# A change to a kernel

A Trainium2 kernel in raw Bass. Each change is traced through the code before it is run; then its result is given, and at the end why.

## The inputs

From the reference program:

~~~python
kernel_name = 'mk_xattn_ffn_d2_seqx_r8_87a907'
~~~

The reference program's inputs, by name, type and shape:

~~~text
x: float32 [16, 128, 128]
ctx_1024: float32 [16, 128, 128]
L0_xattn_Wq: float32 [128, 128]
L0_xattn_bq: float32 [128]
L0_xattn_Wk: float32 [128, 128]
L0_xattn_bk: float32 [128]
L0_xattn_Wv: float32 [128, 128]
L0_xattn_bv: float32 [128]
L0_xattn_Wo: float32 [128, 128]
L0_xattn_bo: float32 [128]
L0_ffn_gate_w: float32 [128, 8]
L0_ffn_gate_b: float32 [8]
L0_ffn_w1: float32 [8, 128, 512]
L0_ffn_b1: float32 [8, 512]
L0_ffn_w2: float32 [8, 512, 128]
L0_ffn_b2: float32 [8, 128]
L0_ffn_ws1: float32 [128, 512]
L0_ffn_bs1: float32 [512]
L0_ffn_ws2: float32 [512, 128]
L0_ffn_bs2: float32 [128]
L1_xattn_Wq: float32 [128, 1024]
L1_xattn_Wk: float32 [128, 1024]
L1_xattn_Wv: float32 [128, 1024]
L1_xattn_Wo: float32 [1024, 128]
L1_xattn_bo: float32 [128]
L1_ffn_Wg: float32 [8, 128]
L1_ffn_W1: float32 [8, 352, 128]
L1_ffn_W2: float32 [8, 352, 128]
L1_ffn_W3: float32 [8, 128, 352]
~~~

## The kernel

This version passes the check below. Parts that the changes do not touch are left out, as marked.

~~~python
from contextlib import ExitStack
import numpy as np
import concourse.bass as bass
from concourse import mybir
F32 = mybir.dt.float32
F32R = mybir.dt.float32r
U32 = mybir.dt.uint32
ALU = mybir.AluOpType
ACT = mybir.ActivationFunctionType
AX_X = mybir.AxisListType.X
B, S, D = 16, 128, 128
TOK = B * S
H = 16
HD0, HD1 = 8, 64
INNER1 = H * HD1
E = 8
HID0, HID1 = 512, 352
E0 = E + 1
EPS = 1e-5
GROUP = 512
NG = TOK // GROUP
BPG = GROUP // S
QUADS = H // 4
UNITS = QUADS * BPG
NU = NG * UNITS
AHEAD = 4
SLOTS = 6
SCALE0 = 1.0 / (D / H) ** 0.5
# ... lines 29 to 33 left out
WCOLS = max(WCOLS0, WCOLS1)
WCHUNK = WCOLS // 2
RING = 4
LAG = 3
def span(start, size):
    return slice(start, start + size) if isinstance(start, int) else bass.ds(start, size)
def until(eng, sem, value):
    if not isinstance(value, int) or value > 0:
        eng.wait_ge(sem, value)
def group(g):
    return slice(g * GROUP, (g + 1) * GROUP)
def tile(t):
    return slice(t * 128, (t + 1) * 128)
NORMS = [(2 * l + p, g) for l in range(2)
# ... lines 48 to 53 stand in the diff
              {"stats": 6, "power": 7, "scale": 8, "turn": 9, "copy": 10, "split": 11}]
def norm_at(l, n, stage):
    g, u = divmod(n, UNITS)
    at = []
# ... lines 58 to 91 left out
        self.psum, self.filled, self.read = psum, filled, read
        self.order = []
# ... lines 94 to 100 left out
def build(nc, a, out):
    gate_rows = nc.dram_tensor("gate_rows", [2, E, TOK], F32, kind="Internal").ap()
    with ExitStack() as ctx:
        def sb(name, shape, dt=F32, stack=ctx):
            return stack.enter_context(nc.sbuf_tensor(name, shape, dt))
        def sem(name):
            return ctx.enter_context(nc.semaphore(name))
        bank = [ctx.enter_context(nc.psum_tensor(f"bank{i}", [128, GROUP], F32)) for i in range(8)]
# ... lines 109 to 111 left out
        xt_hi, xt_lo = sb("xt_hi", [128, TOK], F32R), sb("xt_lo", [128, TOK], F32R)
# ... lines 113 to 116 left out
        zeros = sb("zeros", [128, WCHUNK])
# ... lines 118 to 134 left out
        w_hi = [sb(f"w_hi{i}", [128, WCOLS], F32R) for i in range(2)]
        w_lo = [sb(f"w_lo{i}", [128, WCOLS], F32R) for i in range(2)]
# ... lines 137 to 139 left out
        x_in, ct_in = [sem(f"x_in{g}") for g in range(NG)], [sem(f"ct_in{g}") for g in range(NG)]
        const_in, late_in, wo1_in = sem("const_in"), sem("late_in"), sem("wo1_in")
        dve, pool_own = sem("dve"), sem("pool_own")
        ct_split = sem("ct_split")
# ... lines 144 to 150 stand in the diff
        stored, finished = sem("stored"), sem("finished")
        dve_n = [0]
        def seq(ins):
            dve_n[0] += 1
            ins.then_inc(dve, 1)
            return dve_n[0]
        def norm_stats(v, phase, g):
# ... lines 158 to 160 left out
            elif phase == 2:
                v.wait_ge(bank7.read, bank7.done(("y", 0, g)))
            else:
                last = ("O", phase // 2, (g + 1) * BPG - 1)
                turns = layers[phase // 2][0].side_turns(*last[::2])
                v.wait_ge(turns.read, turns.done(last))
# ... lines 167 to 178 left out
        def norm_scale(v, phase, g):
            v.wait_ge(pow_done, NORM_NO[phase, g] + 1)
            for t in range(g * BPG, (g + 1) * BPG):
                ins = v.tensor_scalar(xn[:, tile(t)], x[:, tile(t)], meanvar[:, 2 * t:2 * t + 1],
                                      rstd[:, t:t + 1], ALU.subtract, ALU.mult)
            ins.then_inc(xn_ready, 1)
        def norm_turns(phase, g):
            return bank7 if (phase == 2 and g) or (phase == 3 and g < NG - 1) else bank6
        def norm_turn(pe, phase, g):
# ... lines 188 to 190 left out
            for b in range(BPG):
                ins = pe.transpose(turns.psum[:, tile(b)], xn[:, tile(g * BPG + b)], ident[:, :])
            ins.then_inc(turns.filled, 1)
        def norm_copy(act, phase, g):
            turns = norm_turns(phase, g)
            act.wait_ge(turns.filled, turns.upto(("norm", phase, g)))
            act.activation(xt[:, group(g)], turns.psum[:, :], ACT.Copy).then_inc(turns.read, 1)
        def norm_split(v, phase, g):
            turns = norm_turns(phase, g)
            v.wait_ge(turns.read, turns.done(("norm", phase, g)))
            k = seq(v.tensor_copy(xt_hi[:, group(g)], xt[:, group(g)]))
            v.wait_ge(dve, k)
            v.tensor_tensor(xt_lo[:, group(g)], xt[:, group(g)], xt_hi[:, group(g)].bitcast(F32),
                            ALU.subtract).then_inc(xt_ready, 1)
        def split_context(v, g):
            v.wait_ge(ct_in[g], 16)
            k = seq(v.tensor_copy(ct_hi[:, group(g)], ct[:, group(g)]))
            v.wait_ge(dve, k)
            v.tensor_tensor(ct_lo[:, group(g)], ct[:, group(g)], ct_hi[:, group(g)].bitcast(F32),
                            ALU.subtract).then_inc(ct_split, 1)
        def add_bias(p, phase, g):
            p.wait_ge(xn_ready, NORM_NO[phase, g] + 1)
            xv = x[:, group(g)].rearrange("p (b d) -> p b d", b=BPG)
            bb = bo[phase // 2][:, :].rearrange("p (o d) -> p o d", o=1).to_broadcast([128, BPG, D])
            p.tensor_tensor(xv, xv, bb, ALU.add).then_inc(bo_added, 1)
        def y_turn(pe, l, g):
            X = layers[l][1]
            pe.wait_ge(X.y_added, NG * (X.n - 2) + g + 1)
            until(pe, bank7.read, bank7.before(("y", l, g)))
            for b in range(BPG):
                ins = pe.transpose(bank[7][:, tile(b)], y[:, tile(g * BPG + b)], ident[:, :])
            ins.then_inc(bank7.filled, 1)
        def y_add(v, l, g):
            v.wait_ge(bank7.filled, bank7.upto(("y", l, g)))
            v.tensor_tensor(x[:, group(g)], bank[7][:, :], x[:, group(g)], ALU.add).then_inc(bank7.read, 1)
        def logits_tensor(pe, r):
            l, t0, nt = ROUTES[r]
            last = 2 * l + 1, (t0 + nt) // BPG - 1
            turns = norm_turns(*last)
            pe.wait_ge(turns.read, turns.done(("norm",) + last))
            until(pe, bank7.read, bank7.before(("logits", r)))
            for i in range(nt):
                ins = pe.matmul(bank[7][:, i * E:(i + 1) * E], xt[:, tile(t0 + i)], gw[l][:, :], start=True, stop=True)
            ins.then_inc(bank7.filled, 1)
        def rows_tensor(pe, r):
# ... lines 236 to 238 left out
            pe.transpose(bank[7][0:E * nt, 0:128], combine[:, 0:E * nt], ident[:, :]).then_inc(bank7.filled, 1)
        route_k = {}
        def route_vector(v, r, step):
# ... lines 242 to 249 left out
            if step == 1:
                v.wait_ge(bank7.read, bank7.done(("logits", r)))
            elif step:
                v.wait_ge(dve, route_k[0])
            if step == 0:
                v.wait_ge(bank7.filled, bank7.upto(("logits", r)))
                ps = bank[7][:, 0:nt * E].rearrange("p (t e) -> p t e", e=E)
                if l == 0:
                    bias = gb[:, :].rearrange("p (o e) -> p o e", o=1).to_broadcast([128, nt, E])
                    v.tensor_tensor(lg, ps, bias, ALU.add).then_inc(bank7.read, 1)
                else:
                    v.tensor_copy(lg, ps).then_inc(bank7.read, 1)
# ... lines 262 to 296 left out
        def rows_vector(v, r):
# ... lines 298 to 300 left out
            v.tensor_copy(combine_t[0:E * nt, :], bank[7][0:E * nt, 0:128]).then_inc(bank7.read, 1)
# ... lines 302 to 304 left out
        def route_sync(sp, r):
            l, t0, nt = ROUTES[r]
            sp.wait_ge(bank7.read, bank7.done(("rows", r)))
# ... lines 308 to 311 left out
        class Attention:
            def __init__(self, l, stack):
                self.l = l
                n = f"{l}"
                s = lambda name: sem(name + n)
                self.w_loaded = s("w_loaded")
                self.scored, self.maxed, self.exped = s("scored"), s("maxed"), s("exped")
# ... lines 319 to 321 left out
                self.cleared = s("cleared")
                self.keys_v, self.keys_p, self.keys_high = s("keys_v"), s("keys_p"), s("keys_high")
                b_ = lambda name, shape, dt=F32: sb(name + n, shape, dt, stack)
# ... lines 325 to 345 stand in the diff
                self.side_at = side_jobs(l)
                self.out_per = 4 if l == 0 else 2
            def early_sides(self, n):
                early = self.l == 0 or n % UNITS == 0 or len(self.side_at[n]) > 1
                return [job for job in self.side_at[n] if job[0] == "V" and early]
# ... lines 351 to 360 left out
            def side_turns(self, name, item):
                spare = name == "V" and item < BPG or name == "O" and item >= BPG * (NG - 1)
# ... lines 363 to 369 left out
        def three(pe, ps, w_hi, w_lo, m_hi, m_lo):
            pe.matmul(ps, w_lo, m_hi, start=True, stop=False)
            pe.matmul(ps, w_hi, m_lo, start=False, stop=False)
            return pe.matmul(ps, w_hi, m_hi, start=False, stop=True)
# ... lines 374 to 388 left out
        def keys_low(v, A, block, job):
            turns = A.qk_turns(block, job)
            v.wait_ge(A.keys_high, 4 * block + job + 1)
            v.tensor_tensor(by_batch(A.k_lo[block % 2], job), turns.psum[:, :].rearrange("p (b s) -> p b s", b=BPG),
                            by_batch(A.k_hi[block % 2], job).bitcast(F32), ALU.subtract).then_inc(turns.read, 1)
        def att_tensor(pe, A):
            l = A.l
            def qk_job(block, job):
# ... lines 397 to 404 left out
                else:
                    pe.wait_ge(bank6.read, bank6.done(("norm", 0, g)))
                pe.matmul(turns.psum[:, :], A.w[w][:, :], (xt if w == "q" else ct)[:, group(g)],
                          start=True, stop=True).then_inc(turns.filled, 1)
            def side_job(name, item):
# ... lines 410 to 412 left out
                if name == "V" and l == 0:
                    t = item
                    pe.wait_ge(ct_in[t // BPG], 16)
                    ins = pe.matmul(side_ps, ct[:, t * S:(t + 1) * S], A.w["v"][:, :], start=True, stop=True)
                elif name == "V":
# ... lines 418 to 420 left out
                    for k in range(2):
                        c = tile(g * BPG + b + k)
                        ins = three(pe, side_ps[:, k * 256:(k + 1) * 256], ct_hi[:, c], ct_lo[:, c], wv_hi[:, w], wv_lo[:, w])
                else:
                    g, b = divmod(item, BPG)
                    pe.wait_ge(A.out_copied, (g + 1) * UNITS // A.out_per - (1 if l and b < 2 else 0))
                    parts = QUADS if l == 0 else 8
                    for i in range(parts):
                        at = A.ot_slot(g, i) * GROUP
                        ins = pe.matmul(side_ps, A.ot[:, at + b * S:at + (b + 1) * S],
                                        A.wo[:, i * D:(i + 1) * D], start=(i == 0), stop=(i == parts - 1))
                ins.then_inc(turns.filled, 1)
            def score(n):
# ... lines 434 to 442 left out
                else:
                    turns = A.qk_turns(block, 3)
                    pe.wait_ge(turns.read, turns.done(("qk", l, block, 3)))
                    pe.wait_ge(xt_ready, SPLIT_NO[2, g] + 1)
                until(pe, A.exped, n - 1)
                keys = slice(b * 512, (b + 1) * 512)
                if l == 0:
                    ins = pe.matmul(ps[:, :], A.q[g % 2][:, tile(b)], A.k[block % 2][:, keys], start=True, stop=True)
                else:
                    t, k_hi, k_lo = tile(g * BPG + b), A.k_hi[block % 2], A.k_lo[block % 2]
                    ins = three(pe, ps[:, :], xt_hi[:, t], xt_lo[:, t], k_hi[:, keys], k_lo[:, keys])
                ins.then_inc(A.scored, 1)
            def turn(n):
                pe.wait_ge(A.normed, n + 1)
                if n < 2:
                    spare = (bank2, bank3)[n]
                    pe.wait_ge(spare.read, len(spare.order))
                if n > 1:
                    pe.wait_ge(*A.copied(n - 2))
                for j in range(4):
                    ins = pe.transpose(bank[2 + n % 2][:, j * 128:(j + 1) * 128],
                                       A.p[n % SLOTS][:, j * 128:(j + 1) * 128], ident[:, :])
                ins.then_inc(A.turned, 1)
            def weigh(n):
# ... lines 467 to 476 left out
                pe.wait_ge(turns.read, turns.done(("V", l, v_item)))
                pt = A.pt[n % 2]
                for j in range(4):
                    if l == 0:
                        at = (b * H + 4 * quad + j) * 32
                        ins = pe.matmul(ps[32 * j:32 * j + 32, b * 128:(b + 1) * 128], A.v[:, at:at + 32],
                                        pt[:, j * 128:(j + 1) * 128], start=True, stop=True)
                    else:
# ... lines 485 to 487 left out
                        ins = pe.matmul(ps[64 * half:64 * half + 64, col:col + 128],
                                        A.v[block % 2][:, at:at + 64],
                                        pt[:, j * 128:(j + 1) * 128], start=True, stop=True)
                ins.then_inc(A.weighed, 1)
            if l == 0:
                pe.wait_ge(A.w_loaded, 16 * A.n_loads)
            else:
                pe.wait_ge(wo1_in, 16)
                pe.wait_ge(aw_split, 2)
                pe.wait_ge(bank6.read, bank6.done(("head", H - 1)))
                pe.wait_ge(layers[0][1].hi_done, layers[0][1].per * E0)
# ... lines 499 to 516 left out
            if l:
                pe.wait_ge(layers[0][1].y_added, NG * (E0 - 1))
            for n in range(NU + 2):
                if n + 4 < NU:
                    score(n + 4)
                if n < NU:
                    turn(n)
                    for job in A.qk_at(n):
                        qk_job(*job)
# ... lines 526 to 531 stand in the diff
                    for job in A.late_sides(n):
                        side_job(*job)
                for item in norm_at(l, n, "turn"):
                    norm_turn(pe, *item)
# ... lines 536 to 544 left out
        def att_scalar(act, A):
            l = A.l
            def exps(n):
# ... lines 548 to 550 left out
                for j in range(4):
                    col = (n % SLOTS) * 4 + j
                    ins = act.activation(A.p[n % SLOTS][:, j * 128:(j + 1) * 128],
                                         bank[n % 2][:, j * 128:(j + 1) * 128], ACT.Exp,
                                         bias=negmax[:, col:col + 1], scale=1.0, accum_out=total[:, col:col + 1])
                ins.then_inc(A.exped, 1)
            def copy_out(n):
                act.wait_ge(A.turned, n + 1)
                until(act, A.weighed, n - 1)
                act.activation(A.pt[n % 2][:, :], bank[2 + n % 2][:, :], ACT.Copy).then_inc(A.turned_a, 1)
            def qk_copy(block, job):
# ... lines 562 to 564 left out
                g, turns, w = block // QUADS, A.qk_turns(block, job), "kq"[job]
                act.wait_ge(turns.filled, turns.upto(("qk", l, block, job)))
                out_, bias, scale = ((A.q, A.bq_scaled, SCALE0) if w == "q" else (A.all_k, A.bias["k"], 1.0))
                until(act, A.scored, UNITS * (g - 1))
# ... lines 569 to 579 stand in the diff
                    qk_copy(1, job)
                if job == 0:
                    exps(1)
            exps(2)
            for n in range(NU + 1):
# ... lines 585 to 587 left out
                if n + 3 < NU:
# ... lines 589 to 591 left out
                        qk_copy(*job)
                for item in norm_at(l, n, "copy"):
                    norm_copy(act, *item)
                if n and (l or (n - 1) % 2 == 0):
# ... lines 596 to 605 stand in the diff
                until(p, A.scored, BPG * (block - 1))
                kk = A.k[block % 2][:, :].rearrange("p (b h s) -> p b h s", b=BPG, h=4)[:, :, j, :]
                ins = p.tensor_tensor(kk, A.all_k[g % 2][:, :].rearrange("p (b s) -> p b s", b=BPG),
                                      masks[:, 4 * quad + j:4 * quad + j + 1].rearrange("p (b s) -> p b s", b=1)
                                      .to_broadcast([128, BPG, S]), ALU.mult)
                if j == 3:
                    ins.then_inc(A.keys_p, 1)
            if l == 0:
# ... lines 614 to 620 stand in the diff
                pr = A.p[n % SLOTS][:, :].rearrange("p (h s) -> p h s", h=4)
                p.tensor_tensor(pr, pr, rtotal[:, s:s + 4].rearrange("p (h o) -> p h o", o=1).to_broadcast([128, 4, 128]),
# ... lines 623 to 628 stand in the diff
                    add_bias(p, *item)
                if 8 <= n < 8 + 8 * 4 and n % 4 == 0:
                    e, piece = divmod((n - 8) // 4, 4)
                    split_weights(p, layers[l][1], e, e, piece // 2, piece % 2)
        def att_vector(v, A):
# ... lines 634 to 640 left out
            def invert(n):
                v.wait_ge(A.exped, n + 1)
# ... lines 643 to 645 left out
            def copy_out(n):
                v.wait_ge(A.turned, n + 1)
                until(v, A.weighed, n - 1)
                v.tensor_copy(A.pt[n % 2][:, :], bank[2 + n % 2][:, :]).then_inc(A.turned_v, 1)
            def out_copy(chunk):
# ... lines 651 to 657 left out
                if l == 0:
                    v.tensor_copy(A.ot[:, group(A.ot_slot(g, c))], ps[:, :]).then_inc(A.out_copied, 1)
# ... lines 660 to 664 left out
            def head_keys(block, j):
                g, quad = divmod(block, QUADS)
                v.wait_ge(bank6.read, bank6.done(("qk", 0, QUADS * g, 0)))
                until(v, A.scored, BPG * (block - 1))
                kk = A.k[block % 2][:, :].rearrange("p (b h s) -> p b h s", b=BPG, h=4)[:, :, j, :]
                ins = v.tensor_scalar(kk, A.all_k[g % 2][:, :].rearrange("p (b s) -> p b s", b=BPG),
                                      masks[:, 4 * quad + j:4 * quad + j + 1], None, ALU.mult)
                if j == 1:
                    ins.then_inc(A.keys_v, 1)
            def side(name, item):
# ... lines 675 to 677 left out
                if name == "V" and l == 0:
                    b = item % BPG
                    until(v, A.weighed, UNITS * (item // BPG) - BPG + b + 1 if item >= BPG else 0)
                    if item < BPG:
                        v.wait_ge(A.cleared, 1)
                    vv = A.v[:, b * 512:(b + 1) * 512].rearrange("p (h c) -> p h c", h=H)[:, :, 0:HD0]
                    v.tensor_tensor(vv, side_ps.rearrange("p (h c) -> p h c", h=H),
                                    A.bv[:, :].rearrange("p (h c) -> p h c", h=H), ALU.add).then_inc(turns.read, 1)
                elif name == "V":
                    block, b = divmod(item, BPG)
                    until(v, A.weighed, item + 1 - 8 + 1)
                    v.tensor_copy(A.v[block % 2][:, b * 256:(b + 2) * 256], side_ps).then_inc(turns.read, 1)
                else:
                    t = item
                    xs = x[:, t * D:(t + 1) * D]
                    v.wait_ge(bo_added, NG * l + t // BPG + 1)
                    v.tensor_tensor(xs, side_ps, xs, ALU.add).then_inc(turns.read, 1)
# ... lines 695 to 711 left out
            for n in range(NU + 3):
# ... lines 713 to 730 left out
                if "rows_copy" in steps:
                    rows_vector(v, r)
                if 0 in steps:
# ... lines 734 to 741 stand in the diff
                    if item[0]:
                        norm_split(v, *item)
                for item in norm_at(l, n, "stats"):
# ... lines 745 to 747 left out
                for step in steps:
                    if isinstance(step, int) and step:
                        route_vector(v, r, step)
            for job in A.side_at[NU]:
                side(*job)
        class Experts:
            def __init__(self, l, stack):
                self.l = l
                n = f"_x{l}"
                s = lambda name: sem(name + n)
# ... lines 758 to 763 stand in the diff
                self.at = {w: k * hid for k, w in enumerate(names)}
# ... lines 765 to 774 stand in the diff
                self.route = 0 if l == 0 else NG
                self.logits_at, self.rows_at = (5, 13) if l == 0 else (6, 10)
# ... lines 777 to 783 stand in the diff
                self.gate_part_in = [s(f"gate_part{g}_in") for g in range(NG)]
                self.h_ps, self.acted, self.multiplied = s("h_ps"), s("acted"), s("multiplied")
                self.hi_done, self.lo_done, self.h_used = s("hi_done"), s("lo_done"), s("h_used")
                self.y_added, self.y_read = s("y_added"), s("y_read")
            def heads_at(self, first, j):
                return {14 + 2 * i: i for i in range(H // 2)}.get(j) if first and self.l == 0 else None
            def keys_at(self, last, j):
                return {2: 0, 4: 1, 6: 2, 9: 3}.get(j) if last and self.l == 0 else None
            def w(self, halves, i, name, cols, rows=128):
                return halves[i][0:rows, self.at[name] + cols.start:self.at[name] + cols.stop]
# ... lines 794 to 809 left out
        def ffn_sync(sp, X):
            def body(pair, n):
                for i in range(n):
                    s = 2 * pair + i
                    load_weights(sp, X, s)
                    if X.l == 0:
                        sp.wait_ge(X.hi_done, X.per * (s - 1))
# ... lines 817 to 834 left out
        def split_weights(p, X, e, i, chunk, low):
            c = slice(chunk * X.cols // 2, (chunk + 1) * X.cols // 2)
            if not low:
# ... lines 838 to 840 left out
                p.tensor_tensor(w_hi[i][:, c], w_raw[:, c], zeros[:, 0:X.cols // 2], ALU.add).then_inc(X.rounded, 1)
                return
            p.wait_ge(X.rounded, 2 * e + chunk + 1)
            p.tensor_tensor(w_lo[i][:, c], w_raw[:, c], w_hi[i][:, c].bitcast(F32), ALU.subtract).then_inc(X.raw_split, 1)
        def ffn_pool(p, X):
# ... lines 846 to 855 left out
            body((X.n - 1) // 2, 2 - X.n % 2)
            if X.l == 0:
                p.wait_ge(aw_in, 48)
# ... lines 859 to 865 stand in the diff
        def head_weights_tensor(pe, X, i):
            pe.wait_ge(aw_in, 48)
            for k, turns in enumerate((bank7, bank6)):
                rows = slice(HD1 * k, HD1 * (k + 1))
                until(pe, turns.read, turns.before(("head", 2 * i + k)))
                pe.matmul(turns.psum[:, 0:D], X.aw_raw["k"][rows, tile(i)], X.aw_raw["q"][rows, tile(i)],
                          start=True, stop=True).then_inc(turns.filled, 1)
        def head_weights_vector(v, i):
            for k, turns in enumerate((bank7, bank6)):
                c = tile(2 * i + k)
                v.wait_ge(turns.filled, turns.upto(("head", 2 * i + k)))
                done = seq(v.tensor_scalar(wkq_hi[:, c], turns.psum[:, 0:D], SCALE1, None, ALU.mult))
                v.wait_ge(dve, done)
# ... lines 879 to 907 stand in the diff
                width = X.width(hb)
                unit = j // X.nb
                ps = bank[4 + unit % 2]
                if hb == 0:
                    until(pe, X.y_read, ubase + unit - 1)
                pe.wait_ge(X.hi_done, base + j + 1)
                pe.wait_ge(X.lo_done, base + j + 1)
                wc = slice(hb * 128, (hb + 1) * 128)
                hi, lo = X.w(w_hi, i, "out", wc, width), X.w(w_lo, i, "out", wc, width)
                hh, hl = X.h_hi[j % RING][0:width, :], X.h_lo[j % RING][0:width, :]
                pe.matmul(ps[:, :], lo, hh, start=(hb == 0), stop=False)
                pe.matmul(ps[:, :], hi, hl, start=False, stop=False)
                pe.matmul(ps[:, :], hi, hh, start=False, stop=(hb == X.nb - 1)).then_inc(X.h_used, 1)
            def body(pair, n):
                e0 = 2 * pair
# ... lines 923 to 929 stand in the diff
                        norm_turn(pe, 2 * X.l + 1, NG - 1)
                    if first and j == X.logits_at:
                        logits_tensor(pe, X.route)
                    if first and j == X.rows_at:
                        rows_tensor(pe, X.route)
                    if X.heads_at(first, j) is not None:
                        head_weights_tensor(pe, X, X.heads_at(first, j))
# ... lines 937 to 949 left out
        def ffn_scalar(act, X):
            def body(pair, n):
                e0 = 2 * pair
                base = X.per * e0
                first, last = isinstance(pair, int) and pair == 0, isinstance(pair, int) and pair > 0
                for j in range(n * X.per):
                    if first and j == 4:
# ... lines 957 to 964 stand in the diff
                    act.wait_ge(X.h_ps, base + j + 1)
                    if X.l == 0:
                        bias = b1[j // X.per][:, hb:hb + 1]
                        if j % X.per == 0:
                            act.wait_ge(X.bias_in[j // X.per], pair * 16 + 16)
                        until(act, X.lo_done, base + j - 3)
                        act.activation(X.h[r][:, :], bank[r][:, :], ACT.Gelu, bias=bias).then_inc(X.acted, 1)
                        until(act, X.h_used, base + j - 3)
                        act.activation(X.h_hi[r][:, :], bank[r][:, :], ACT.Gelu, bias=bias).then_inc(X.hi_done, 1)
                        continue
                    until(act, X.multiplied, base + j - 3)
                    act.activation(X.act[r][0:width, :], bank[2 * (j % 2)][0:width, :], ACT.Silu).then_inc(X.acted, 1)
                    if not (isinstance(e0, int) and e0 == 0 and j == 0):
                        high(base, j - 1)
            def high(base, j):
                width, r = X.width(j % X.nb), j % RING
                act.wait_ge(X.multiplied, base + j + 1)
# ... lines 982 to 988 stand in the diff
            def low(base, j):
                width, r = X.width(j % X.nb), j % RING
                v.wait_ge(X.hi_done, base + j + 1)
                until(v, X.h_used, base + j - 3)
                v.tensor_tensor(X.h_lo[r][0:width, :], X.h[r][0:width, :], X.h_hi[r][0:width, :].bitcast(F32),
                                ALU.subtract).then_inc(X.lo_done, 1)
            def gather(p, j):
                e0, base, ubase = 2 * p, 2 * X.per * p, 2 * NG * p
                unit = j // X.nb
                tg = unit % NG
# ... lines 999 to 1001 left out
                v.wait_ge(X.h_used, base + j + 1)
                ps = bank[4 + unit % 2]
                if isinstance(e, int) and e == 0:
                    if X.l == 0:
                        v.tensor_scalar(y[:, m], ps[:, :], b2[:, 0:1], None, ALU.add).then_inc(X.y_read, 1)
                    else:
                        v.wait_ge(X.gate_part_in[tg], 16)
                        v.tensor_tensor(y[:, m], ps[:, :], X.gate[0][:, m], ALU.mult).then_inc(X.y_read, 1)
                    return
                if X.l == 0 and isinstance(e, int) and e == 1:
                    v.wait_ge(X.gate_part_in[tg], 16)
# ... lines 1013 to 1016 left out
                if X.l == 0:
                    v.scalar_tensor_tensor(out=X.weighted[:, :], in0=ps[:, :], scalar=b2[:, span(e, 1)], in1=gate,
                                           op0=ALU.add, op1=ALU.mult).then_inc(X.y_read, 1)
                else:
                    v.tensor_tensor(X.weighted[:, :], ps[:, :], gate, ALU.mult).then_inc(X.y_read, 1)
                v.wait_ge(X.y_read, ubase + unit + 1)
                v.tensor_tensor(y[:, m], y[:, m], X.weighted[:, :], ALU.add).then_inc(X.y_added, 1)
            def body(p, n):
                base = 2 * X.per * p
                zero, last = isinstance(p, int) and p == 0, isinstance(p, int) and p > 0
                for j in range(n * X.per):
# ... lines 1028 to 1037 left out
                        head_weights_vector(v, X.heads_at(zero, j - 1))
                    if X.keys_at(last, j - 1) is not None:
                        keys_low(v, layers[1][0], 0, X.keys_at(last, j - 1))
                    if last and j - 1 in X.turn_at:
# ... lines 1042 to 1051 stand in the diff
                        width, r = X.width(j % X.nb), j % RING
                        v.wait_ge(X.acted, base + j + 1)
                        until(v, X.hi_done, base + j - 3)
                        v.tensor_tensor(X.h[r][0:width, :], bank[2 * (j % 2) + 1][0:width, :], X.act[r][0:width, :],
                                        ALU.mult).then_inc(X.multiplied, 1)
                        if not (zero and j == 0):
                            low(base, j - 1)
                    done = j - LAG - 1
                    if (done + 1) % X.nb == 0 and not (zero and done < 0):
                        gather(p, done)
            X.loop(v, body)
            tail = X.n - 1 if X.n % 2 else X.n - 2
# ... lines 1064 to 1069 stand in the diff
            if X.l:
                for g in range(len(X.turn_at), NG):
                    y_add(v, 1, g)
        layers = []
# ... lines 1074 to 1079 left out
        A0 = layers[0][0]
        A0.loads = [(A0.w["k"][:, :], a["wk0"]), (A0.w["q"][:, :], a["wq0"]), (A0.bias["k"][:, :], a["bk"]),
                    (A0.bias["q"][:, :], a["bq"]), (A0.w["v"][:, :], a["wv0"]), (A0.bv[:, :], a["bv"].to_broadcast([128, D])), (A0.wo[:, :], a["wo0"])]
        A0.n_loads = len(A0.loads)
        constants = [(masks, "masks"), (ident, "ident"), (minus_half, "minus_half")]
        late = [(euler, "euler"), (expert_no, "expert_no"), (gw[0], "gw0"), (gw[1], "gw1"), (b2, "b2")]
        N_LATE = len(late) + 3
        block = ctx.enter_context(nc.Block())
        @block.tensor
        def _(pe):
            pe.wait_ge(const_in, 16 * len(constants))
            norm_turn(pe, 0, 0)
            for l, (A, X) in enumerate(layers):
                att_tensor(pe, A)
                if l == 0:
                    pe.wait_ge(late_in, 16 * N_LATE)
                ffn_tensor(pe, X)
        @block.sync
        def _(sp):
# ... lines 1099 to 1106 left out
            for dst, src in A0.loads[:2]:
                sp.dma_start(dst, src).then_inc(A0.w_loaded, 16)
            for dst, name in constants:
                sp.dma_start(dst[:, :], a[name]).then_inc(const_in, 16)
            for dst, src in A0.loads[2:]:
                sp.dma_start(dst, src).then_inc(A0.w_loaded, 16)
            for dst, name in late:
                sp.dma_start(dst[:, :], a[name]).then_inc(late_in, 16)
            sp.dma_start(gb[:, :], a["gb"].to_broadcast([128, E])).then_inc(late_in, 16)
            for l in range(2):
                sp.dma_start(bo[l][:, :], a[f"bo{l}"].to_broadcast([128, D])).then_inc(late_in, 16)
# ... lines 1118 to 1120 left out
            for l, (A, X) in enumerate(layers):
                if l:
                    sp.wait_ge(layers[0][1].raw_split, 2 * E0)
                load_weights(sp, X, 0)
                load_weights(sp, X, 1)
                if l == 0:
                    for i in range(2):
                        sp.dma_start(b1[i][:, :], a["b1"][i * 128:(i + 1) * 128]).then_inc(X.bias_in[i], 16)
# ... lines 1129 to 1135 stand in the diff
                t = slice(g * BPG, (g + 1) * BPG)
                sp.dma_start(out[t].rearrange("b s d -> s b d"), x[:, group(g)].rearrange("s (b d) -> s b d", b=BPG)
                             ).then_inc(finished, 16)
            sp.wait_ge(finished, 16 * NG)
        @block.scalar
        def _(act):
            norm_copy(act, 0, 0)
            for A, X in layers:
                att_scalar(act, A)
# ... lines 1145 to 1155 stand in the diff
        @block.vector
        def _(v):
# ... lines 1158 to 1164 stand in the diff
                if l == 0:
                    v.wait_ge(late_in, 16 * N_LATE)
                ffn_vector(v, X)
# ... lines 1168 to 1219 left out
~~~

## The check

Each version is built for the chip and then run in the instruction-level simulator with its race detector on. The run must end, and the outputs must be finite and agree with the reference within bounds. A version can fail by a data race, a semaphore race, a deadlock, NaN or inf, wrong values, a read of memory that it has not written, or a refusal by the build. The simulator fills memory that was never written with NaN and refuses most reads of bytes that still belong to an earlier tile. The race detector takes semaphore waits and drains, with what follows from them, as order. Queue order serves between TensorE's matmuls and transposes, except in the row-tile case below; on another engine it does not order a compute instruction's write after an earlier compute instruction's read, whatever the distance. It also counts as data races, when nothing orders them, two engines on one PSUM bank and 32-partition quadrant, reads included; two matmuls from different row tiles of one tiling mode into one bank and quadrant; and two Pool instructions in which different Q7 cores both read or both write the same 16 partitions, the cores being counted from each operand's start partition. A wait on an engine's compute instruction covers its earlier compute instructions. Most reads of SBUF or PSUM bytes last written under another tensor's name are refused, padding included.

## Change 1, to the kernel above

~~~diff
--- before.py
+++ after.py
@@ -48,6 +48,7 @@
          for p, g in ((0, 0), (0, 1), (0, 2), (1, 0), (0, 3), (1, 1), (1, 2), (1, 3))]
 NORM_NO = {item: n for n, item in enumerate(NORMS)}
 SPLIT_NO = {item: n for n, item in enumerate(item for item in NORMS if item[0])}
+CONTEXT_STEPS = [15, 31, 47, 48]
 OWN_STEPS = [{"stats": 0, "power": 1, "scale": 2, "turn": 3, "copy": 4, "bias": 4, "split": 5},
              {"y_turn": 0, "y_add": 1, "stats": 4, "power": 5, "scale": 6, "turn": 7, "copy": 8, "bias": 8, "split": 9}]
 NEXT_STEPS = [{"stats": 8, "power": 9, "scale": 10, "turn": 11, "copy": 12, "split": 13},
@@ -144,7 +145,7 @@
         norm_in, pow_done, xn_ready = sem("norm_in"), sem("pow_done"), sem("xn_ready")
         xt_ready = sem("xt_ready")
         bank2, bank3, bank6, bank7 = [Turns(bank[i], sem(f"bank{i}_filled"), sem(f"bank{i}_read")) for i in (2, 3, 6, 7)]
-        bo_added = sem("bo_added")
+        bo_added, bias_scaled = sem("bo_added"), sem("bias_scaled")
         aw_in, aw_split = sem("aw_in"), sem("aw_split")
         route_diff, route_exp = sem("route_diff"), sem("route_exp")
         combined = sem("combined")
@@ -325,21 +326,22 @@
                 self.p = [b_(f"p{i}_", [128, 512]) for i in range(SLOTS)]
                 self.pt = [b_(f"pt{i}_", [128, 512]) for i in range(2)]
                 if l == 0:
+                    self.k = [b_(f"k{i}_", [128, BPG * 4 * S]) for i in range(2)]
                     self.w = {w: b_("w" + w, [128, D]) for w in "kqv"}
                     self.wo = b_("wo", [128, QUADS * D])
                     self.bias = {w: b_("b" + w, [128, 1]) for w in "qk"}
                     self.bq_scaled, self.bv = b_("bq_scaled", [128, 1]), b_("bv", [128, D])
                     self.q = [b_(f"q{i}_", [128, GROUP]) for i in range(2)]
                     self.all_k = [b_(f"all_k{i}_", [128, GROUP]) for i in range(2)]
-                    self.k = [b_(f"k{i}_", [128, BPG * 4 * S]) for i in range(2)]
                     self.v = b_("v", [128, BPG * H * 32])
                     self.ot = b_("ot", [128, (QUADS + 1) * GROUP])
                 else:
                     self.wo = wo1
-                    self.v = [b_(f"v{i}_", [128, BPG * 256]) for i in range(2)]
-                    self.ot = b_("ot", [128, 8 * GROUP])
                     self.k_hi, self.k_lo = [None] * 2, [None] * 2
                     for i in (1, 0):
+                        if i == 0:
+                            self.v = [b_(f"v{i}_", [128, BPG * 256]) for i in range(2)]
+                            self.ot = b_("ot", [128, 8 * GROUP])
                         self.k_hi[i] = b_(f"k_hi{i}_", [128, BPG * 4 * S], F32R)
                         self.k_lo[i] = b_(f"k_lo{i}_", [128, BPG * 4 * S], F32R)
                 self.qk_jobs = 2 if l == 0 else 4
@@ -526,6 +528,9 @@
                 if n < NU:
                     for job in A.early_sides(n):
                         side_job(*job)
+                if NU <= n < NU + layers[l][1].early:
+                    pe.wait_ge(A.exped, NU)
+                    hidden(pe, layers[l][1], 0, 0, n - NU, 0)
                 if n >= 2:
                     weigh(n - 2)
                 if n < NU:
@@ -569,11 +574,9 @@
                 act.activation(out_[g % 2][:, :], turns.psum[:, :], ACT.Identity, bias=bias[:, :],
                                scale=scale).then_inc(turns.read, 1)
             if l == 0:
-                act.wait_ge(A.cleared, 2)
+                act.wait_ge(bias_scaled, 1)
                 for job in range(2):
                     qk_copy(0, job)
-            else:
-                act.wait_ge(layers[0][1].y_added, NG * (E0 - 1))
             exps(0)
             for job in range(4):
                 if l:
@@ -596,10 +599,6 @@
                     copy_out(n - 1)
         def att_pool(p, A):
             l = A.l
-            if l == 0:
-                p.memset(A.v[:, :], 0.0).then_inc(A.cleared, 1)
-            else:
-                add_bias(p, 2, 0)
             def head_keys(block, j):
                 g, quad = divmod(block, QUADS)
                 p.wait_ge(bank6.read, bank6.done(("qk", 0, QUADS * g, 0)))
@@ -614,7 +613,6 @@
                 for block in range(2):
                     for j in (2, 3):
                         head_keys(block, j)
-                add_bias(p, 0, 0)
             for n in range(NU):
                 s = (n % SLOTS) * 4
                 p.wait_ge(A.inverted, n + 1)
@@ -623,6 +621,10 @@
                                 ALU.mult).then_inc(A.normed, 1)
                 if l == 0 and n % 4 >= 2 and n // 4 + 2 < QUADS * NG:
                     head_keys(n // 4 + 2, n % 4)
+                if n == 4:
+                    if l == 0:
+                        p.wait_ge(late_in, 16 * N_LATE)
+                    add_bias(p, 2 * l, 0)
                 for item in norm_at(l, n, "power"):
                     norm_power(p, *item)
                 for item in norm_at(l, n, "bias"):
@@ -734,8 +736,8 @@
                     route_vector(v, r, 0)
                 if l == 0 and n % 4 in (1, 2) and n // 4 + 2 < QUADS * NG:
                     head_keys(n // 4 + 2, n % 4 - 1)
-                if l == 0 and n < NU and n % UNITS == UNITS - 1:
-                    split_context(v, n // UNITS)
+                if l == 0 and n in CONTEXT_STEPS:
+                    split_context(v, CONTEXT_STEPS.index(n))
                 if n > 2 and (n - 2) % A.out_per == 0:
                     out_copy((n - 2) // A.out_per - 1)
                 for item in norm_at(l, n, "split"):
@@ -758,6 +760,7 @@
                 self.n = E0 if l == 0 else E
                 self.nb = JOBS0 if l == 0 else JOBS1
                 self.per = self.nb * NG
+                self.early = 2 - l
                 hid = HID0 if l == 0 else HID1
                 self.width = lambda hb: min(128, hid - 128 * hb)
                 names = ("in", "out") if l == 0 else ("in", "up", "out")
@@ -765,10 +768,10 @@
                 self.cols = (len(names) - 1) * hid + self.nb * 128
                 b_ = lambda name, shape, dt=F32: sb(name + n, shape, dt, stack)
                 self.gate = [b_(f"gate{i}_", [128, TOK]) for i in range(2)]
+                self.act = [b_(f"act{i}_", [128, GROUP]) for i in range(RING)] if l else None
                 self.h = [b_(f"h{i}_", [128, GROUP]) for i in range(RING)]
                 self.h_hi = [b_(f"hh{i}_", [128, GROUP], F32R) for i in range(RING)]
                 self.h_lo = [b_(f"hl{i}_", [128, GROUP], F32R) for i in range(RING)]
-                self.act = [b_(f"act{i}_", [128, GROUP]) for i in range(RING)] if l else None
                 if l == 0:
                     self.aw_raw = {w: b_("aw_raw_" + w, [128, INNER1]) for w in "vqk"}
                 self.bias_in = [s("bias_in_a"), s("bias_in_b")]
@@ -777,7 +780,7 @@
                 self.steps_at = ({6: (0,), 7: (1,), 8: (2,), 9: (3,), 11: (4, 5), 12: (6, 7)} if l == 0 else
                                  {7: (0, 1, 2), 8: (3, 4, 5), 9: (6, 7)})
                 last = self.per if l else 0
-                self.turn_at = [last + self.nb * (g + 1) + LAG + 1 for g in range(1 if l == 0 else 2)]
+                self.turn_at = [last + self.nb * (g + 1) + LAG + (3, 1)[l] for g in range(1 if l == 0 else 2)]
                 self.weighted = b_("weighted", [128, GROUP])
                 self.w_in, self.rounded, self.raw_split = s("w_in"), s("rounded"), s("raw_split")
                 self.gate_in = [s("gate_in_a"), s("gate_in_b")]
@@ -859,7 +862,7 @@
                 for i in range(2):
                     c = slice(512 * i, 512 * (i + 1))
                     p.tensor_tensor(wv_hi[:, c], X.aw_raw["v"][:, c], zeros[:, 0:512], ALU.add).then_inc(pool_own, 1)
-                    p.wait_ge(pool_own, i + 2)
+                    p.wait_ge(pool_own, i + 1)
                     p.tensor_tensor(wv_lo[:, c], X.aw_raw["v"][:, c], wv_hi[:, c].bitcast(F32),
                                     ALU.subtract).then_inc(aw_split, 1)
                 norm_power(p, 2, 0)
@@ -879,29 +882,29 @@
                 v.scalar_tensor_tensor(out=wkq_lo[:, c], in0=turns.psum[:, 0:D], scalar=SCALE1,
                                        in1=wkq_hi[:, c].bitcast(F32), op0=ALU.mult, op1=ALU.subtract
                                        ).then_inc(turns.read, 1)
+        def hidden(pe, X, e, i, j, base):
+            tg, hb = divmod(j % X.per, X.nb)
+            width = X.width(hb)
+            m = slice(tg * GROUP, (tg + 1) * GROUP)
+            c = slice(hb * 128, hb * 128 + width)
+            if j % X.per == 0:
+                pe.wait_ge(X.raw_split, 2 * e + 2)
+            if isinstance(e, int) and e == 0 and j == 2 - X.l:
+                for spare in (bank2, bank3):
+                    pe.wait_ge(spare.read, len(spare.order))
+            if isinstance(e, int) and e == 0 and hb == 0:
+                pe.wait_ge(xt_ready, SPLIT_NO[2 * X.l + 1, tg] + 1)
+            if X.l == 0:
+                until(pe, X.hi_done, base + j - 3)
+                three(pe, bank[j % 4][0:width, :], X.w(w_hi, i, "in", c), X.w(w_lo, i, "in", c),
+                      xt_hi[:, m], xt_lo[:, m]).then_inc(X.h_ps, 1)
+            else:
+                until(pe, X.multiplied, base + j - 1)
+                for k, w in enumerate(("in", "up")):
+                    ins = three(pe, bank[2 * (j % 2) + k][0:width, :], X.w(w_hi, i, w, c), X.w(w_lo, i, w, c),
+                                xt_hi[:, m], xt_lo[:, m])
+                ins.then_inc(X.h_ps, 1)
         def ffn_tensor(pe, X):
-            def hidden(e, i, j, base):
-                tg, hb = divmod(j % X.per, X.nb)
-                width = X.width(hb)
-                m = slice(tg * GROUP, (tg + 1) * GROUP)
-                c = slice(hb * 128, hb * 128 + width)
-                if j % X.per == 0:
-                    pe.wait_ge(X.raw_split, 2 * e + 2)
-                if isinstance(e, int) and e == 0 and j == 2 - X.l:
-                    for spare in (bank2, bank3):
-                        pe.wait_ge(spare.read, len(spare.order))
-                if isinstance(e, int) and e == 0 and hb == 0:
-                    pe.wait_ge(xt_ready, SPLIT_NO[2 * X.l + 1, tg] + 1)
-                if X.l == 0:
-                    until(pe, X.hi_done, base + j - 3)
-                    three(pe, bank[j % 4][0:width, :], X.w(w_hi, i, "in", c), X.w(w_lo, i, "in", c),
-                          xt_hi[:, m], xt_lo[:, m]).then_inc(X.h_ps, 1)
-                else:
-                    until(pe, X.multiplied, base + j - 1)
-                    for k, w in enumerate(("in", "up")):
-                        ins = three(pe, bank[2 * (j % 2) + k][0:width, :], X.w(w_hi, i, w, c), X.w(w_lo, i, w, c),
-                                    xt_hi[:, m], xt_lo[:, m])
-                    ins.then_inc(X.h_ps, 1)
             def outward(j, base, ubase):
                 i = (j // X.per) % 2
                 tg, hb = divmod(j % X.per, X.nb)
@@ -923,7 +926,8 @@
                 base, ubase = X.per * e0, NG * e0
                 first, last = isinstance(pair, int) and pair == 0, isinstance(pair, int) and pair > 0
                 for j in range(n * X.per):
-                    hidden(e0 + j // X.per, j // X.per, j, base)
+                    if not (first and j < X.early):
+                        hidden(pe, X, e0 + j // X.per, j // X.per, j, base)
                     if not (first and j < LAG):
                         outward(j - LAG, base, ubase)
                     if first and j == 3:
@@ -957,8 +961,6 @@
                         norm_copy(act, 2 * X.l + 1, NG - 1)
                     if X.keys_at(last, j - 1) is not None:
                         keys_high(act, layers[1][0], 0, X.keys_at(last, j - 1))
-                    if X.l == 0 and last and j == X.turn_at[0] + 6:
-                        norm_copy(act, 2, 0)
                     e, hb = e0 + j // X.per, j % X.nb
                     width = X.width(hb)
                     r = j % RING
@@ -982,7 +984,9 @@
                 until(act, X.h_used, base + j - 3)
                 act.activation(X.h_hi[r][0:width, :], X.h[r][0:width, :], ACT.Copy).then_inc(X.hi_done, 1)
             X.loop(act, body)
-            if X.l:
+            if X.l == 0:
+                norm_copy(act, 2, 0)
+            else:
                 high(0, X.per * X.n - 1)
         def ffn_vector(v, X):
             norm_stats(v, 2 * X.l + 1, NG - 1)
@@ -1042,10 +1046,8 @@
                         y_add(v, X.l, X.turn_at.index(j - 1))
                     if last and X.l == 0 and j == X.turn_at[0] + 1:
                         norm_stats(v, 2, 0)
-                    if last and X.l == 0 and j == X.turn_at[0] + 4:
+                    if last and X.l == 0 and j == X.turn_at[0] + 3:
                         norm_scale(v, 2, 0)
-                    if last and X.l == 0 and j == X.turn_at[0] + 7:
-                        norm_split(v, 2, 0)
                     if X.l == 0:
                         low(base, j)
                     else:
@@ -1064,6 +1066,8 @@
             rest = X.per * (X.n - tail)
             if X.l:
                 low(X.per * tail, rest - 1)
+            else:
+                norm_split(v, 2, 0)
             for done in range(rest - LAG - 1, rest):
                 if (done + 1) % X.nb == 0:
                     gather(tail // 2, done)
@@ -1129,7 +1133,7 @@
                 else:
                     for r in range(1, NG):
                         route_sync(sp, r)
-                sp.wait_ge(X.h_ps, 1)
+                sp.wait_ge(X.h_ps, X.early + 1)
                 ffn_sync(sp, X)
             for g in range(NG):
                 sp.wait_ge(bank7.read, bank7.done(("y", 1, g)))
@@ -1145,11 +1149,11 @@
                 ffn_scalar(act, X)
         @block.gpsimd
         def _(p):
-            p.memset(zeros[:, :], 0.0).then_inc(pool_own, 1)
+            p.memset(zeros[:, :], 0.0)
+            p.memset(A0.v[:, :], 0.0).then_inc(A0.cleared, 1)
             p.wait_ge(const_in, 16 * len(constants))
             norm_power(p, 0, 0)
-            p.wait_ge(late_in, 16 * N_LATE)
-            p.wait_ge(pool_own, 1)
+            p.wait_ge(A0.cleared, 1)
             for A, X in layers:
                 att_pool(p, A)
                 ffn_pool(p, X)
@@ -1158,7 +1162,7 @@
             norm_stats(v, 0, 0)
             norm_scale(v, 0, 0)
             v.wait_ge(A0.w_loaded, 16 * A0.n_loads)
-            v.tensor_scalar(A0.bq_scaled[:, :], A0.bias["q"][:, :], SCALE0, None, ALU.mult).then_inc(A0.cleared, 1)
+            v.tensor_scalar(A0.bq_scaled[:, :], A0.bias["q"][:, :], SCALE0, None, ALU.mult).then_inc(bias_scaled, 1)
             v.wait_ge(const_in, 16 * len(constants))
             for l, (A, X) in enumerate(layers):
                 att_vector(v, A)
~~~

### Trace

1. The hunks in order.
- `CONTEXT_STEPS`: `split_context` trips become 15, 31, 47, 48.
- New semaphore `bias_scaled`.
- SBUF order: layer 0's `k` goes ahead of `w`; layer 1's `v`, `ot` go between pair 1 and pair 0 of `k_hi`/`k_lo`.
- PE runs `hidden` early, at n = 64 (and 65 in layer 0), after `exped >= 64`.
- Scalar waits `bias_scaled` instead of `cleared >= 2`; its `y_added` wait goes.
- Pool's `A.v` memset moves to the start; both group-0 `add_bias` calls move to n = 4.
- `early = 2 - l`; `act` is placed before `h`.
- `turn_at` for layer 0 goes from 8 to 10.
- `pool_own` wait becomes i+1.
- `hidden` is hoisted; early jobs are skipped in the body.
- Phase-2 group-0 copy and split move behind the loops; scale goes from +4 to +3.
- Sync waits `h_ps >= early + 1`.

2. Context split. UNITS = 16, NU = 64, and the indices of 15, 31, 47, 48 are 0..3, so each group is still split once. `v.wait_ge(ct_in[g], 16)` guards the read, and `v.wait_ge(dve, k)` stands between the high and low parts, with `k` taken in the new program order. No printed write touches `ct` later. Closed.

3. Semaphore values at the start. `pool_own` used to start at 1 from the zeros memset; now the first `wv_hi` makes it 1 and the wait is 1, the second 2 and 2. Who orders `zeros` before Pool reads it? The second memset carries `cleared`, and Pool waits `A0.cleared >= 1`, which covers the earlier memset. `cleared` now has one source. Scalar needs `bq_scaled` and `bias["k"]`: Vector waits for all of `w_loaded`, then increments `bias_scaled`. Closed.

4. Bias adds. At n = 4 in layer 0 Pool waits `late_in`, then adds to `x` group 0. The smallest printed "bias" step is 4, and the new call stands before the `norm_at(..., "bias")` loop, so group 0 keeps count 1. In layer 1 the steps start at 8. An O job for group 0 waits `bo_added >= NG*l + 1`; `out_copied` for a full group comes only after 16 units, beyond n = 4. Earlier readers of group 0 are covered by the `xn_ready` wait. Closed.

5. Early `hidden`, layer 0. j = 0 writes `bank[0]` at n = 64, j = 1 writes `bank[1]` at n = 65. The last exponentials read banks 0 and 1; `pe.wait_ge(A.exped, NU)` covers them, and each exponential needs `negmax`, hence the maximum over the same bank. Banks 2 and 3 are first touched at j = 2, which stays in the body behind `spare.read`. In layer 1 j = 0 writes banks 0 and 1, and j = 1 stays in the body.
Weights: Pool's split of expert 0 runs at n = 8..20, so `raw_split >= 2` is reachable. `xt_ready` for (1,0) or (3,0) comes within attention, before Vector's last trips. `exps(63)` is issued at Scalar trip 60, needs `scored` 64 from PE trip 59, and nothing from PE trip 64. No cycle.

6. `h_ps >= 1` no longer says that attention is finished on PE. What does each consumer overwrite?
Layer 0 offsets: `p`, `pt` 0–16 KiB, `k` 16–32, then `w`, `wo`, biases and `q`. Expert buffers: gates 0–16, `h` 16–24, `h_hi` 24–32, `h_lo` 32–40.
Scalar may write `h` and `h_hi` after `h_ps >= 1`; those are `k`, last read by score 63, which precedes `exped` 64. `h_lo` covers `wo`, still needed by the last O matmuls, but Vector writes it after `for job in A.side_at[NU]: side(*job)`, where it consumes those O results. The body's DMAs wait for `h_ps >= 3`, issued after every `weigh`, so gates over `pt` are safe. This reordering of `k` is what carries the early job.

7. Layer 1: `k_hi1`, `k_lo1` 16–32, `v` 32–40, `ot` 40–56, pair 0 at 56–72. Experts: `act` 16–24 and `h` 24–32 lie over pair 1, `h_hi` over `v`, `h_lo` over `ot`. Scalar writes `act[0]` after `h_ps >= 1`: only keys, dead by then. `h_hi` is written in `high`, behind `multiplied`, which Vector gives after its attention code. Sync waits 2, a body job. Closed.

8. From layer 0 experts to layer 1 attention. Pair 0, filled during the experts, stays at 56 KiB: the moved tensors sum to the same bytes. Pair 1 now lies over `h` and `h_hi`. Is the removed Scalar wait missed? `exps(0)` writes `p[0]` over `gate[0]`, and PE's scores 0..3 stand before its printed `y_added` wait. In the Vector tail, `gather(15)` for group 3 still reads `gate[0]` after `norm_split`.
The exponential takes `bias=negmax[...]`, and a `maxed` semaphore exists; the wait itself is in the omitted lines 548–550. The maximum is produced in `att_vector`, behind `ffn_vector` on Vector, and a wait on it covers the gathers. `keys_high` for block 1 follows `exps(0)`. The last gather waits `h_used`, so PE has left `h_hi` and `h_lo` too. The later `ot` writes over `aw_raw` and `weighted` wait for PE's `weighed`, and PE waited `aw_split` and `y_added` before. Closed by data dependence.

9. The moved transpose. The last body has 16 jobs. Vector's group-0 gather is at j = 7, giving `y_added` 7*4 + 1 = 29, the value `y_turn` waits for. With `turn_at` = 10, `y_add` and stats come at Vector j = 11 and scale at 13. Pool's `norm_power(2, 0)` follows its body and does not need Vector's later trips.
PE's `norm_turn(2, 0)` is in omitted lines 937–949. The old offsets, scale +4, copy +6, split +7, fit a turn at +5, now 15, inside the body; that remains an inference. Copy at +6 = 16 would miss the body, and it is moved behind it. Scalar's loop needs no result of the copy; `norm_split` waits for `bank6.read`, then `gather(15)` follows. No cycle.

10. Does y at 10 instead of 8 swap places with key job 3 at 9? If both used bank 7 and the order list were fixed, PE would wait for ever. The `order` construction and `qk_turns` are in omitted lines, so nothing is held against the change.

11. Weighing. No printed line shows a fault. The riskiest new access is Scalar's `h[0]` write while PE still weighs; `pe.wait_ge(A.exped, NU)` with `k` placed under `h` closes it. The residual risk is the unseen turn order of step 10. The forecast is a pass.

Verdict before the run: it passes the check (chance of passing: 77 in 100).

### Result

The version passed the check.

## Why change 1 passed

A near version deadlocked:

~~~text
DeadlockException: Deadlock detected!
simulate(): machine quiescent with 15 timeline(s) still parked — deadlock:
  Core 0: DVE waits for PE, PE waits for DVE.
  The program has branches, so an instruction said to be still to come may never run.
  Core 0: DVE is stuck at I-11500 (TensorTensor, kernel.py:226): bank7_filled (Sem124) is 103 and must be >= 104. PE I-5272 (Matmult, kernel.py:222) would add 1, but comes 3 instructions after I-5269, where PE is stuck; 1 more instruction would add to it.
[cut]
~~~

From that version to this one:

~~~diff
--- before.py
+++ after.py
@@ -781,5 +781,5 @@
                                  {7: (0, 1, 2), 8: (3, 4, 5), 9: (6, 7)})
                 last = self.per if l else 0
-                self.turn_at = [last + self.nb * (g + 1) + LAG + (3, 2)[l] for g in range(1 if l == 0 else 2)]
+                self.turn_at = [last + self.nb * (g + 1) + LAG + (3, 1)[l] for g in range(1 if l == 0 else 2)]
                 self.weighted = b_("weighted", [128, GROUP])
                 self.w_in, self.rounded, self.raw_split = s("w_in"), s("rounded"), s("raw_split")
~~~

A tight place is the layer 1 half of the edited `turn_at` line. There JOBS1 is 3 (352 columns in blocks of 128), `per` is 12 and LAG is 3. With `(3, 1)[l]` the list is 19 and 22. Vector calls `y_add` one trip later, through `X.turn_at.index(j - 1)`, at j = 20 and 23. The last pair's body has 24 trips, 0 to 23, so the second call takes the last trip.

The near version's `(3, 2)[l]` gives 20 and 23. The second `y_add` would need j = 24, which does not exist. The tail loop `for g in range(len(X.turn_at), NG)` starts at g = 2, so `y_add(v, 1, 1)` is never issued and one `bank7.read` increment is missing. The message fits: DVE is stuck in the `y_add` instruction because `bank7_filled` is 103 and must be 104. PE is stuck 3 instructions before I-5272, the last of `y_turn`'s four transposes, so at the first one. Its unmet wait is likely `bank7.before(("y", l, g))` for group 2, since Vector's gathers come before the tail's `y_add`. The rule comes from the code: every turn on a bank needs its read counted before the next turn.

The early `hidden` jobs hold through `pe.wait_ge(A.exped, NU)` and the placing of the keys: layer 0's `k` under `h` and `h_hi`, layer 1's pair 1 of `k_hi`/`k_lo` under `act` and `h`.

On a chip. No chip run of this version is shown, and a pass in the simulator leaves that open.

The trace in hindsight. The forecast was right. Steps 5 to 8 decided it; their offsets, the 16 trips and the count 29 recount correctly. Step 9 tested layer 0's turn at 10 against its body of 16 trips, but no step ran layer 1's values 19 and 22 against its body of 24, where a value one higher deadlocks. Those values are the same as before the change. Steps 8, 9 and 10 rested on left-out lines: the wait in `exps`, the place of `norm_turn(pe, 2, 0)`, and bank 7's order with key job 3. The pass settles these in the simulator: no deadlock from the turn order, and no race reported over `gate[0]`.

To carry over. When a change moves a step that is keyed to a loop trip, compute that trip for each layer, with any offset such as `j - 1`, and compare it with the loop's last trip. Then check that a tail loop starting at `len(X.turn_at)` leaves no item unissued.
